# A change to a kernel

A Trainium2 kernel in raw Bass. Each change is traced through the code before it is run; then its result is given, and at the end why.

## The inputs

From the reference program:

~~~python
kernel_name = 'mk_adaln_d1_jaxref_r8_09df8c'
~~~

The reference program's inputs, by name, type and shape:

~~~text
L0_attn_x: float32 [32, 256, 128]
L0_attn_wq: float32 [128, 128]
L0_attn_wk: float32 [128, 128]
L0_attn_wv: float32 [128, 128]
L0_attn_wgq: float32 [128, 64]
L0_attn_wgk: float32 [128, 64]
L0_attn_wgv: float32 [128, 64]
L0_attn_r_out_w: float32 [64, 128]
L0_attn_gate_local_w: float32 [16, 8]
L0_attn_gate_remote_w: float32 [16, 8]
L0_attn_w_out: float32 [128, 128]
L0_ffn_gate_w1: float32 [128, 128]
L0_ffn_gate_b1: float32 [128]
L0_ffn_gate_w2: float32 [8, 128]
L0_ffn_gate_b2: float32 [8]
L0_ffn_W1: float32 [512, 128]
L0_ffn_b1: float32 [512]
L0_ffn_W2: float32 [128, 512]
L0_ffn_b2: float32 [128]
L0_ffn_TW1: float32 [8, 512, 128]
L0_ffn_Tb1: float32 [8, 512]
L0_ffn_TW2: float32 [8, 128, 512]
L0_ffn_Tb2: float32 [8, 128]
L0_c: float32 [32, 128]
L0_wmod: float32 [128, 768]
~~~

## The kernel

This version passes the check below. Parts that the changes do not touch are left out, as marked.

~~~python
from contextlib import ExitStack
import numpy as np
import concourse.bass as bass
from concourse import mybir
F32 = mybir.dt.float32
BF16 = mybir.dt.bfloat16
ALU = mybir.AluOpType
ACT = mybir.ActivationFunctionType
AX = mybir.AxisListType
P = 128
D = 128
H, HD = 16, 8
LH = 8
W = 32
NL = 64
E = 8
HALF = 2 * W
BIG = 1e30
def adaln_block(nc, ins, out):
    x_d = ins["L0_attn_x"]
    B, S, _ = x_d.shape
    F = ins["L0_ffn_W1"].shape[0]
    T = S // P
    NB = S // W
    BT = P // W
    POOL = S // NL
    G = H // 4
    LG = LH // 4
    J = P // E
    GB = 8
    NG = B // GB
# ... lines 32 to 38 stand in the diff
        def sem(name):
            return ctx.enter_context(nc.semaphore(name))
        SB = [ctx.enter_context(nc.psum_tensor(f"SB{k}", [P, 512], F32)) for k in range(4)]
        WB = [ctx.enter_context(nc.psum_tensor(f"WB{k}", [P, 512], F32)) for k in range(4)]
        wq, wk = sb("wq", [P, D]), sb("wk", [P, D])
        wv = sb("wv", [P, D])
        wgq, wgk = sb("wgq", [P, NL]), sb("wgk", [P, NL])
        wgv = sb("wgv", [P, NL])
        r_out = sb("r_out", [P, T, D])
        w_out_half = sb("w_out_half", [P, D])
# ... lines 49 to 53 left out
        PT = sb("PT", [P, G * 2 * S + 2 * P])
        PT_sum = sb("PT_sum", [P, G, S])
        wmod = PT[:, 0:6 * D]
        W1 = PT[:, 6 * D:6 * D + F].rearrange("p (c h) -> p c h", c=F // P)
        W2 = PT[:, 6 * D + F:6 * D + 2 * F]
        gate_w1, gate_w2, ga_row = (PT[0:n, 6 * D + 2 * F + k * P:6 * D + 2 * F + (k + 1) * P]
                                    for k, n in enumerate((P, E, B)))
        gate_col = sb("gate_col", [P, 2])
        gate_w1T, gate_w2T = sb("gate_w1T", [P, D]), sb("gate_w2T", [P, E])
        gate_b1, gate_b2 = sb("gate_b1", [P, 1]), sb("gate_b2", [E, 1])
        b1_col, b2_col = sb("b1_col", [P, FC]), sb("b2_col", [P, 1])
        tb1, tb2 = sb("tb1", [E, F]), sb("tb2", [E, D])
        W1T, W2T = sb("W1T", [P, F]), sb("W2T", [P, FC, D])
        TW1 = sb("TW1", [P, F // J, D])
        TW2 = sb("TW2", [P, D // J, F])
# ... lines 69 to 78 stand in the diff
        wait_carrier = sb("wait_carrier", [1, 1])
        minus_half, eps_row = sb("minus_half", [P, T]), sb("eps_row", [P, T])
        siluT = sb("siluT", [P, B])
        saT, ca1T, sbT, cb1T, gbT = (sb(n, [P, B]) for n in ("saT", "ca1T", "sbT", "cb1T", "gbT"))
        GA = sb("GA", [P, B * D])
# ... lines 84 to 86 left out
        st_a, st_d = sb("st_a", [P, T, 6]), sb("st_d", [P, T, 6])
        mv_a, mv_d = sb("mv_a", [P, T, 2]), sb("mv_d", [P, T, 2])
        ve_a, ve_d = sb("ve_a", [P, T]), sb("ve_d", [P, T])
        rstd_a, rstd_d = sb("rstd_a", [P, T]), sb("rstd_d", [P, T])
        xn_a, xn_d = sb("xn_a", [P, T, D]), sb("xn_d", [P, T, D])
        hT, hpT = sb("hT", [P, S]), sb("hpT", [P, NL])
# ... lines 93 to 98 left out
        GQT, GKT = sb("GQT", [P, S]), sb("GKT", [NL, NL])
        GKBD = sb("GKBD", [P, LH, NL])
        V_rows = sb("V_rows", [P, T, D])
        VBD = sb("VBD", [P, NB, 4, HD * G])
        GVBD = sb("GVBD", [P, 2, LG, W])
# ... lines 104 to 112 stand in the diff
        gT = sb("gT", [E, B])
        e_rows = sb("e_rows", [E, E, J])
        Gd = sb("Gd", [P, NG * J * GB])
# ... lines 116 to 122 stand in the diff
         wqT_ready, attn_w_ready, gate_w_done, gate_w_ready, masks_ready, wT_done, wT_ready) = (sem(n) for n in (
             "mod_loaded", "attn_loaded", "w_loaded", "tw_loaded", "x_loaded", "mask_ready", "zeros_ready",
             "head_ready", "silu_exp", "silu_ready", "siluT_done", "siluT_ready", "mod_done", "mod_ready",
             "ga_ready", "ga_stored", "ga_loaded", "wqT_done", "wqT_ready", "attn_w_ready", "gate_w_done",
             "gate_w_ready", "masks_ready", "wT_done", "wT_ready"))
        (stat_a, aggr_a, eps_a, rstd_a_s, xn_a_s, xT_done, hT_ready, hp_ready, qk_done, qt_ready, km_ready,
         k_ready, pts_ready, gqk_done, gq_ready, gkbd_ready) = (sem(n) for n in (
             "stat_a", "aggr_a", "eps_a", "rstd_a_s", "xn_a_s", "xT_done", "hT_ready", "hp_ready", "qk_done",
             "qt_ready", "km_ready", "k_ready", "pts_ready", "gqk_done", "gq_ready", "gkbd_ready"))
        (s_ready, mx_ready, s_sub, p_ready, gv_done, gvbd_ready, v_done, vrows_ready, v_stored, vbd_loaded,
         ls_ready, lmx_ready,
         ls_sub, pl_ready, gates_done, tg_ready) = (sem(n) for n in (
# ... lines 135 to 144 stand in the diff
                             "hid_done", "hid_summed"))
# ... lines 146 to 151 stand in the diff
                ap = ap.unsqueeze(a)
            return ap.to_broadcast(shape)
        def at_least(eng, s, value):
            if not isinstance(value, int) or value > 0:
                eng.wait_ge(s, value)
        def bank_free(eng, it, *users):
            for lag, s, per, n in users:
                b = it - lag
                if isinstance(it, int) and not 0 <= b < B:
                    continue
                at_least(eng, s, per * b + n)
                return
        def pipeline(eng, step, after=None):
            for it in range(4):
                step(it)
# ... lines 167 to 174 left out
        def has(it, lag):
            return not isinstance(it, int) or 0 <= it - lag < B
# ... lines 177 to 201 left out
        def _(sp):
            def load_x(b):
                sp.dma_start(x_all[:, bass.ds(b * S, S)].rearrange("p (t d) -> p t d", t=T),
                             x_d[bass.ds(b, 1)].rearrange("b (t p) d -> p (b t) d", p=P)).then_inc(x_loaded, 16)
            def load(weights, loaded):
                for dst, src in weights:
                    sp.dma_start(dst[:] if not isinstance(dst, bass.AP) else dst, src).then_inc(loaded, 16)
# ... lines 209 to 211 left out
            def step(it):
                if has(it, 0):
                    sp.wait_ge(x_loaded, 16 * (it + 1))
                    if not isinstance(it, int) or it + 1 < B:
                        load_x(it + 1)
# ... lines 217 to 227 stand in the diff
            step(1)
            step(2)
            with sp.Fori(3, B - 1) as it:
# ... lines 231 to 236 stand in the diff
                    sp.dma_start(out[bass.ds(g * GB + j, 1)].rearrange("b (t p) d -> p (b t) d", p=P),
                                 o_sb[j % 2][:].rearrange("p (t d) -> p t d", t=T)).then_inc(stored[j % 2], 16)
            for k in range(2):
                sp.wait_ge(stored[k], 16 * B // 2)
        @block.gpsimd
        def _(pool):
# ... lines 243 to 248 left out
            nc.gpsimd.memset(r_out[:], 0.0).then_inc(zeros_ready, 1)
# ... lines 250 to 253 left out
            nc.gpsimd.memset(VBD[:], 0.0).then_inc(pv_done, 1)
# ... lines 255 to 259 left out
            def inv_std(b, aggr, mv, ve, eps, rstd, rstd_s):
                pool.wait_ge(aggr, T * (b + 1))
                nc.gpsimd.tensor_tensor(ve[:], mv[:, :, 1], eps_row[:], ALU.add).then_inc(eps, 1)
                pool.wait_ge(eps, b + 1)
                nc.gpsimd.tensor_tensor(rstd[:], ve[:], minus_half[:], ALU.pow).then_inc(rstd_s, 1)
            def step(it):
                if has(it, 1):
                    b = it - 1
                    pool.wait_ge(k_ready, b + 1)
                    nc.gpsimd.tensor_tensor(KM[:, :, W:KW], bc(K_ch[:], [P, 4, S], 1), bc(bd_scale[:], [P, 4, S], 2), ALU.mult
                                            ).then_inc(km_ready, 1)
                if has(it, 0):
                    inv_std(it, aggr_a, mv_a, ve_a, eps_a, rstd_a, rstd_a_s)
                if has(it, 4):
                    inv_std(it - 4, aggr_d, mv_d, ve_d, eps_d, rstd_d, rstd_d_s)
                if has(it, 2):
                    b = it - 2
                    both = PT[:, 0:G * 2 * S].rearrange("p (g k s) -> p g k s", g=G, k=2)
                    for i in range(2):
                        pool.wait_ge(pt_copied, 4 * b + 2 * (i + 1))
                        pair = slice(2 * i, 2 * i + 2)
                        nc.gpsimd.tensor_tensor(PT_sum[:, pair, :], both[:, pair, 0, :], both[:, pair, 1, :], ALU.add
                                                ).then_inc(pts_ready, 1)
                if has(it, 1):
                    b = it - 1
                    pool.wait_ge(gq_ready, 2 * (b + 1))
                    nc.gpsimd.tensor_tensor(GKBD[0:NL], bc(GKT[:], [NL, LH, NL], 1),
                                            bc(head[0:NL, 0:LH], [NL, LH, NL], 2), ALU.mult).then_inc(gkbd_ready, 1)
                if has(it, 3):
                    b = it - 3
                    pool.wait_ge(yga_ready, b + 1)
                    xb = x_all[:, bass.ds(b * S, S)]
                    nc.gpsimd.tensor_tensor(xb, xb, y_ga[:], ALU.add).then_inc(x1_ready, 1)
                if has(it, 2):
                    b = it - 2
                    pool.wait_ge(ag_ready, b + 1)
                    pool.wait_ge(remg_ready, b + 1)
                    at_least(pool, y_done, b)
                    nc.gpsimd.tensor_tensor(attT[:], a_gated[:], rem_g[:], ALU.add).then_inc(att_ready, 1)
            def after(it):
                if it == 0:
                    pool.wait_ge(head_ready, 1)
                if it == 1:
# ... lines 303 to 305 left out
                    pool.dma_start(GA[:], bc(ga_dram.rearrange("b d -> (b d)"), [P, B * D], 0)).then_inc(ga_loaded, 16)
# ... lines 307 to 311 left out
        def _(act):
            act.wait_ge(mod_loaded, N_MOD)
            nc.scalar.activation(silu_a[:], c_rows[:], ACT.Exp, scale=-1.0).then_inc(silu_exp, 1)
            act.wait_ge(siluT_done, 1)
            nc.scalar.copy(siluT[:], WB[1][:, 0:B]).then_inc(siluT_ready, 1)
# ... lines 317 to 319 left out
            def step(it):
                if has(it, 1):
# ... lines 322 to 324 left out
                    nc.scalar.copy(K_ch[:], WB[0][:, S:2 * S]).then_inc(k_ready, 1)
                    nc.scalar.copy(QT[:], WB[0][:, 0:S]).then_inc(qt_ready, 1)
                if has(it, 2):
                    probs(it - 2, 1)
                if has(it, 1):
                    act.wait_ge(gqk_done, b + 1)
                    nc.scalar.activation(GQT[0:NL], WB[1][0:NL, 0:S], ACT.Copy, scale=SCALE / POOL).then_inc(gq_ready, 1)
                    nc.scalar.copy(GKT[:], WB[1][0:NL, S:S + NL]).then_inc(gq_ready, 1)
                if has(it, 2):
                    probs(it - 2, 2)
                if has(it, 1):
# ... lines 336 to 338 left out
                    nc.scalar.copy(V_rows[:].rearrange("p t n -> p (t n)"), WB[3][:, 0:T * D]).then_inc(vrows_ready, 1)
                if has(it, 2):
                    probs(it - 2, 3)
                if has(it, 2):
# ... lines 343 to 345 left out
                    act.wait_ge(lpt_done, 2 * b + 1)
                    nc.scalar.copy(PL[:, :, 0:S].rearrange("p g (t s) -> p t g s", t=T),
                                   WB[0][:].rearrange("p (t g s) -> p t g s", t=T, g=LG)).then_inc(lpt_copied, 1)
                    act.wait_ge(lpt_done, 2 * b + 2)
                    nc.scalar.copy(PL[:, :, S:S + P],
                                   WB[1][:, 0:2 * P].rearrange("p (g s) -> p g s", g=LG)).then_inc(lpt_copied, 1)
                    for q in range(4):
                        act.wait_ge(pt_done, 4 * b + (q + 1))
                        nc.scalar.copy(PT[:, q * 2 * S:(q + 1) * 2 * S], SB[q][:]).then_inc(pt_copied, 1)
                if has(it, 4):
                    b = it - 4
                    act.wait_ge(x2T_done, b + 1)
                    nc.scalar.activation(h2T[:, bass.ds(b * S, S)], SB[0][:, 0:S], ACT.Identity,
                                         scale=cb1T[:, bass.ds(b, 1)], bias=sbT[:, bass.ds(b, 1)]).then_inc(h2T_ready, 1)
                    act.wait_ge(hid_done, b + 1)
                    nc.scalar.activation(SB[1][:, 0:S], SB[1][:, 0:S], ACT.Relu, bias=gate_b1[:],
                                         accum_out=hsum[:, bass.ds(b, 1)]).then_inc(hid_summed, 1)
                if has(it, 0):
                    act.wait_ge(xT_done, it + 1)
                    at_least(act, hp_ready, it)
                    if isinstance(it, int) and it == 0:
                        act.wait_ge(mod_ready, 4)
                    nc.scalar.activation(hT[:], SB[0][:, 0:S], ACT.Identity, scale=ca1T[:, bass.ds(it, 1)],
                                         bias=saT[:, bass.ds(it, 1)]).then_inc(hT_ready, 1)
                if has(it, 1):
                    b = it - 1
                    for t, pl in ((0, PlA), (1, PlB)):
# ... lines 373 to 391 stand in the diff
                    act.wait_ge(wT_done, 2)
                    nc.scalar.copy(W2T[:].rearrange("p c h -> p (c h)"), WB[3][:]).then_inc(wT_ready, 1)
                    act.wait_ge(wT_done, 3)
                    nc.scalar.copy(gate_w1T[:], WB[3][:, 0:P]).then_inc(wT_ready, 1)
                    nc.scalar.copy(gate_w2T[:], WB[3][:, P:P + E]).then_inc(wT_ready, 1)
            pipeline(act, step, after)
# ... lines 398 to 407 left out
        def _(dve):
            n = [0]
            chain = sem("setup_chain")
            def beside(ins_):
                n[0] += 1
                ins_.then_inc(chain, 1)
            def then(ins_):
                beside(ins_)
                dve.wait_ge(chain, n[0])
# ... lines 417 to 419 left out
            nc.vector.tensor_tensor(silu_b[:], silu_c[:], c_rows[:], ALU.mult).then_inc(silu_ready, 1)
# ... lines 421 to 426 left out
            def modulation():
                dve.wait_ge(mod_done, 1)
                for dst, k, add in ((saT, 0, 0.0), (ca1T, 1, 1.0), (sbT, 2, 0.0), (cb1T, 3, 1.0)):
                    nc.vector.tensor_scalar(dst[:], WB[0][:, k * B:(k + 1) * B], add, None, ALU.add).then_inc(mod_ready, 1)
            def stats(src, st, stat, mv, aggr, b):
                for t in range(T):
                    nc.vector.bn_stats(st[:, t, :], src[:, t * D:(t + 1) * D]).then_inc(stat, 1)
                dve.wait_ge(stat, T * (b + 1))
# ... lines 435 to 446 left out
            def lowered(b, k):
                dve.wait_ge(mx_ready, 4 * b + (k + 1))
                at_least(dve, pt_done, 4 * b + (k - 3))
                nc.vector.tensor_tensor(Pr[:, k, :].rearrange("p (w h c) -> p h w c", w=2, h=8),
                                        SB[k][:].rearrange("p (h w c) -> p h w c", w=2, h=8),
                                        bc(mx[:, k, :], [P, 8, 2, W], 2, 2), ALU.subtract).then_inc(s_sub, 1)
# ... lines 453 to 457 left out
            def latent_lowered(b, t, pl, m):
                dve.wait_ge(lmx_ready, 2 * b + (t + 1))
                at_least(dve, lpt_done, 2 * b)
                nc.vector.tensor_tensor(pl[:].rearrange("p k (h n) -> p h k n", n=W),
                                        WB[1 - t][:, 0:LH * m].rearrange("p (h k n) -> p h k n", h=LH, n=W),
                                        bc(lmx[:, t, :], [P, LH, m // W, W], 2, 2), ALU.subtract).then_inc(ls_sub, 1)
            def output_times_ga(b):
                dve.wait_ge(y_done, b + 1)
# ... lines 466 to 468 left out
                nc.vector.tensor_tensor(y_ga[:].rearrange("p (t d) -> p t d", t=T),
                                        WB[3][:, 0:S].rearrange("p (t d) -> p t d", t=T),
                                        bc(GA[:, bass.ds(b * D, D)], [P, T, D], 1), ALU.mult).then_inc(yga_ready, 1)
            def step(it):
# ... lines 473 to 481 left out
                if has(it, 0):
                    dve.wait_ge(rstd_a_s, it + 1)
                    at_least(dve, xT_done, it)
# ... lines 485 to 487 left out
                if has(it, 4):
                    b = it - 4
                    dve.wait_ge(rstd_d_s, b + 1)
                    at_least(dve, x2T_done, b)
                    normed(x_all[:, bass.ds(b * S, S)], mv_d, rstd_d, xn_d, xn_d_s)
# ... lines 493 to 502 stand in the diff
                    at_least(dve, lpv_done, b)
                    nc.vector.tensor_tensor(GVBD[:].rearrange("p k g (h d) -> p (k g) h d", h=4),
                                            bc(WB[1][:, 0:2 * LG * HD].rearrange("p (n d) -> p n d", d=HD), [P, 2 * LG, 4, HD], 2),
                                            bc(pool_bd[:].rearrange("p (h d) -> p h d", h=4), [P, 2 * LG, 4, HD], 1),
                                            ALU.mult).then_inc(gvbd_ready, 1)
                if has(it, 3) and not tail:
                    output_times_ga(it - 3)
# ... lines 510 to 536 stand in the diff
                        if k < 3:
                            maximum(b, k + 1)
                        lowered(b, k)
            def mixed_rows(g, m):
                dve.wait_ge(mix_done, g * 16 + (m + 1))
                psum = (WB if m < 8 else SB)[m % 4][:].rearrange("p (r b) -> p r b", b=GB)
                if m < 8:
                    dst = mW1[:, :, m * 64:(m + 1) * 64].rearrange("p b r -> p r b")
                    base = W1T[:, m * 64:(m + 1) * 64]
                else:
                    c, half = divmod(m - 8, 2)
                    dst = mW2[:, c, :, half * 64:half * 64 + 64].rearrange("p b r -> p r b")
                    base = W2T[:, c, half * 64:half * 64 + 64]
                nc.vector.tensor_tensor(dst, psum, bc(base, [P, 64, GB], 2), ALU.add).then_inc(mixed, 1)
            def experts(g0, g1, done):
# ... lines 552 to 561 stand in the diff
                                            bc(jmask[:], [P, J, GB], 2), ALU.mult).then_inc(g_ready, 1)
                dve.wait_ge(g_done, done + 3)
                for c in range(FC):
                    nc.vector.tensor_scalar(mb1T[:, c, cols], biases[:, c * n_b:(c + 1) * n_b], b1_col[:, c:c + 1], None,
                                            ALU.add).then_inc(g_ready, 1)
                then(nc.vector.tensor_scalar(mb2T[:, cols], biases[:, FC * n_b:(FC + 1) * n_b], b2_col[:], None, ALU.add))
                nc.vector.tensor_tensor(gmb2T[:, cols], mb2T[:, cols], gbT[:, cols], ALU.mult).then_inc(g_ready, 1)
            def after(it):
# ... lines 570 to 575 left out
                if it == 0:
                    dve.wait_ge(attn_loaded, N_ATTN)
                    beside(nc.vector.tensor_copy(wv[:].rearrange("p (h d g) -> p g h d", h=4, d=HD),
                                               wv_in[:].rearrange("p (g h d) -> p g h d", g=G, h=4)))
                    then(nc.vector.tensor_tensor(gate_cols[:, 0:2 * H].rearrange("p (k h) -> p k h", k=2), bc(head[:], [P, 2, H], 1),
                                                 bc(gate_col[:], [P, 2, H], 2), ALU.mult))
                    nc.vector.tensor_scalar(w_out_half[:], w_out[:], 0.5, None, ALU.mult).then_inc(attn_w_ready, 1)
                    for g, sign, size, dst in ((WB[2][0:B, 0:D], ga_sign, ga_abs, ga_row), (WB[2][:, P:P + B], gb_sign, gb_abs, gbT)):
                        then(nc.vector.tensor_scalar(sign[:], g, 0.0, 2.0, ALU.is_ge, ALU.mult))
                        then(nc.vector.scalar_tensor_tensor(size[:], sign[:], -1.0, g, ALU.add, ALU.mult))
                        then(nc.vector.tensor_scalar(size[:], size[:], 0.25, None, ALU.max))
                        then(nc.vector.scalar_tensor_tensor(dst[:], sign[:], -1.0, size[:], ALU.add, ALU.mult))
                    nc.vector.memset(wait_carrier[:], 0.0).then_inc(ga_ready, 1)
# ... lines 589 to 594 stand in the diff
                    beside(nc.vector.tensor_scalar(win_bf[:, 0:W], cur[:], -BIG, None, ALU.mult))
                    beside(nc.vector.tensor_scalar(win_bf[:, W:HALF], cur[:], 1.0, BIG, ALU.subtract, ALU.mult))
                    beside(nc.vector.memset(win_bf[:, HALF:HALF + W], -BIG))
                    beside(nc.vector.memset(KM[:, :, 0:W], 0.0))
                    then(nc.vector.tensor_reduce(one_row[:], ident[:].rearrange("p (k c) -> p c k", k=4), AX.X, ALU.add))
                    beside(nc.vector.tensor_copy(row_sel[:].rearrange("p (k c) -> p k c", k=4), bc(one_row[:], [P, 4, W], 1)))
                    beside(nc.vector.tensor_copy(GQT[NL:P, :].rearrange("p (n k) -> p n k", k=POOL), bc(ident[NL:P, NL:P], [NL, NL, POOL], 2)))
                    beside(nc.vector.tensor_scalar(GKBD[NL:P], bc(tri[NL:P, NL:P], [NL, LH, NL], 1), 1.0, BIG, ALU.subtract, ALU.mult))
                    beside(nc.vector.tensor_copy(e_rows[:], bc(ident[0:E, 0:E], [E, E, J], 2)))
                    then(nc.vector.tensor_reduce(jmask[:], ident[:].rearrange("p (e j) -> p j e", j=J), AX.X, ALU.add))
                    nc.vector.memset(wait_carrier[:], 0.0).then_inc(masks_ready, 1)
            pipeline(dve, step, after)
            def out_row(g, j):
# ... lines 608 to 610 left out
                nc.vector.tensor_tensor(o_sb[j % 2][:], SB[2 + j % 2][:, 0:S], x_all[:, bass.ds((g * GB + j) * S, S)],
                                        ALU.add).then_inc(o_ready, 1)
            def group(g, last):
                for m in range(8, 16):
                    mixed_rows(g, m)
                for j in range(GB):
# ... lines 617 to 619 left out
                    nc.vector.tensor_scalar(fT[j % 2][:], SB[j % 2][:, 0:S], gbT[:, bass.ds(g * GB + j, 1)],
                                            gmb2T[:, bass.ds(g * GB + j, 1)], ALU.mult, ALU.add).then_inc(fT_ready, 1)
# ... lines 622 to 634 left out
        def _(pe):
            mm = nc.tensor.matmul
# ... lines 637 to 643 left out
            mm(WB[2][0:B, 0:D], siluT[:], wmod[:, 2 * D:3 * D], start=True, stop=True).then_inc(mod_done, 1)
# ... lines 645 to 681 left out
            def projections(it):
                b = it - 1
                pe.wait_ge(hT_ready, b + 1)
                bank_free(pe, it, (2, ls_sub, 2, 2))
                mm(WB[0][:, S:2 * S], wk[:], hT[:], start=True, stop=True)
                mm(WB[0][:, 0:S], wq[:], hT[:], start=True, stop=True).then_inc(qk_done, 1)
                pe.wait_ge(hp_ready, b + 1)
                bank_free(pe, it, (2, ls_sub, 2, 1))
                mm(WB[1][0:NL, 0:S], wgq[:], hT[:], start=True, stop=True)
                mm(WB[1][0:NL, S:S + NL], wgk[:], hpT[:], start=True, stop=True).then_inc(gqk_done, 1)
                bank_free(pe, it, (3, remg_ready, 1, 1), (2, vrows_ready, 1, 1))
# ... lines 693 to 695 left out
                    pe.wait_ge(wT_ready, 4)
                for t in range(T):
                    last = mm(WB[3][:, t * D:(t + 1) * D], hT[:, t * P:(t + 1) * P], wv[:], start=True, stop=True)
                last.then_inc(v_done, 1)
# ... lines 700 to 708 stand in the diff
                pe.wait_ge(qt_ready, b + 1)
# ... lines 710 to 716 stand in the diff
                for g in range(G):
                    rows = slice(W * g, W * g + W)
                    mm(SB[g][:].rearrange("p (n j) -> p n j", j=HALF), row_sel[rows, :],
                       bc(win_bf[rows, 0:HALF], [W, 8, HALF], 1), start=True, stop=False, skip_group_check=True)
                for g in range(G):
                    rows = slice(W * g, W * g + W)
                    mm(SB[g][0:W, 0:4 * HALF].rearrange("p (h j) -> p h j", h=4)[:, :, 0:W], row_sel[rows, 0:W],
                       bc(win_bf[rows, HALF:HALF + W], [W, 4, W], 1), start=False, stop=False, skip_group_check=True)
                for t in range(T):
                    for q in range(BT):
                        blk = BT * t + q
                        for g in range(G):
                            rows = slice(W * g, W * g + W)
                            last = mm(SB[g][W * q:W * q + W, 4 * HALF * t:4 * HALF * (t + 1)].rearrange("p (h j) -> p h j", h=4),
                                      QT[rows, W * blk:W * blk + W], KM[rows, :, W * blk:W * blk + HALF],
                                      start=False, stop=True, skip_group_check=True)
                            if blk == NB - 1:
                                last.then_inc(s_ready, 1)
            def probs_T(it):
                b = it - 2
                for q in range(4):
                    pe.wait_ge(p_ready, 4 * b + (q + 1))
                    for k in range(4):
                        before, t = divmod(k, 2)
                        o = (1 - before) * S + t * P
                        last = nc.tensor.transpose(SB[q][:, k * P:(k + 1) * P], Pr[:, q, o:o + P], ident[:])
                    last.then_inc(pt_done, 1)
            def latent_T(it):
                b = it - 2
                pe.wait_ge(pl_ready, 2 * (b + 1))
                bank_free(pe, it, (1, qt_ready, 1, 1))
                for g in range(LG):
                    nc.tensor.transpose(WB[0][:, g * P:(g + 1) * P], PlA[:, 0, g * P:(g + 1) * P], ident[:])
                for g in range(LG):
                    last = nc.tensor.transpose(WB[0][:, (2 + g) * P:(3 + g) * P], PlB[:, 0, g * P:(g + 1) * P], ident[:])
                last.then_inc(lpt_done, 1)
                bank_free(pe, it, (1, gq_ready, 2, 2))
                for g in range(LG):
                    last = nc.tensor.transpose(WB[1][:, g * P:(g + 1) * P], PlB[:, 1, g * P:(g + 1) * P], ident[:])
                last.then_inc(lpt_done, 1)
            def values(it):
# ... lines 758 to 790 stand in the diff
                wgv_h = wgv[:].rearrange("p (g h d) -> p g h d", g=LG, h=4)
                for k in range(2):
                    for h in range(4):
                        last = mm(WB[1][W * h:W * h + W, k * 16:(k + 1) * 16].rearrange("p (g d) -> p g d", g=LG),
                                  hpT[:, k * W:(k + 1) * W], wgv_h[:, :, h, :], start=True, stop=True)
                last.then_inc(gv_done, 1)
            def latent_scores(it):
# ... lines 798 to 800 left out
                for t, m in ((0, W), (1, NL)):
                    if t == 0:
                        pe.wait_ge(gvbd_ready, b + 1)
                    else:
                        bank_free(pe, it, (2, remn_ready, 1, 1), (1, qt_ready, 1, 1))
                    mm(WB[1 - t][:, 0:8 * m].rearrange("p (h j) -> p h j", h=8), GQT[:, t * P:(t + 1) * P],
                       GKBD[:, :, 0:m], start=True, stop=True).then_inc(ls_ready, 1)
            def step(it):
# ... lines 809 to 816 left out
                if has(it, 3):
                    b = it - 3
                    pe.wait_ge(att_ready, b + 1)
                    bank_free(pe, it, (1, vrows_ready, 1, 1))
                    for t in range(T):
                        last = mm(WB[3][:, t * P:(t + 1) * P], attT[:, t * P:(t + 1) * P], w_out_half[:], start=True,
                                  stop=True)
                    last.then_inc(y_done, 1)
                if has(it, 4):
                    pe.wait_ge(xn_d_s, T * (it - 4 + 1))
                    bank_free(pe, it, (2, pt_copied, 4, 1), (5, h2T_ready, 1, 1))
                    for t in range(T):
                        last = nc.tensor.transpose(SB[0][:, t * P:(t + 1) * P], xn_d[:, t, :], ident[:])
# ... lines 830 to 840 stand in the diff
                if has(it, 4):
                    b = it - 4
                    pe.wait_ge(h2T_ready, b + 1)
                    bank_free(pe, it, (2, pt_copied, 4, 2), (5, hid_summed, 1, 1))
                    mm(SB[1][:, 0:S], gate_w1T[:], h2T[:, bass.ds(b * S, S)], start=True, stop=True
                       ).then_inc(hid_done, 1)
                if has(it, 0):
                    pe.wait_ge(xn_a_s, T * (it + 1))
                    bank_free(pe, it, (4, h2T_ready, 1, 1), (2, pt_copied, 4, 1), (1, hT_ready, 1, 1))
# ... lines 850 to 855 stand in the diff
            def experts(g0, g1, ready):
# ... lines 857 to 868 stand in the diff
                    mm(biases[:, c * n_b:(c + 1) * n_b], tb1[:, c * P:(c + 1) * P], gT[:, cols], start=True, stop=True)
                mm(biases[:, FC * n_b:(FC + 1) * n_b], tb2[:], gT[:, cols], start=True, stop=True).then_inc(g_done, 1)
            def after(it):
                if it == B + 1:
                    pe.wait_ge(tg_ready, B)
                    experts(0, 1, 0)
                if it == B + 2:
                    pe.wait_ge(tw_loaded, N_TW)
                    pe.wait_ge(g_ready, N_G0)
                    pe.wait_ge(yga_ready, B)
# ... lines 879 to 887 left out
                if it == 0:
                    pe.wait_ge(attn_loaded, N_ATTN)
                    nc.tensor.transpose(SB[1][:, 0:D], wq[:], ident[:]).then_inc(wqT_done, 1)
                    pe.wait_ge(wqT_ready, 1)
                    pe.wait_ge(attn_w_ready, 1)
                    mm(SB[2][:, 0:2 * H], wqT, gate_cols[:, 0:2 * H], start=True, stop=True).then_inc(gate_w_done, 1)
                if it == 1:
                    pe.wait_ge(w_loaded, N_W)
                    pe.wait_ge(vrows_ready, 1)
# ... lines 897 to 905 left out
                    nc.tensor.transpose(WB[3][:, P:P + E], gate_w2, ident[0:E, 0:E]).then_inc(wT_done, 1)
# ... lines 907 to 953 left out
~~~

## The check

Each version is built for the chip and then run in the instruction-level simulator with its race detector on. The run must end, and the outputs must be finite and agree with the reference within bounds. A version can fail by a data race, a semaphore race, a deadlock, NaN or inf, wrong values, a read of memory that it has not written, or a refusal by the build. The simulator fills memory that was never written with NaN and refuses most reads of bytes that still belong to an earlier tile.

## Change 1, to the kernel above

~~~diff
--- before.py
+++ after.py
@@ -32,7 +32,9 @@
     FC = F // P
     KW = S + W
     SCALE = float(HD) ** -0.5
+    CQ = S // 4
     N_VBD = 16 * 4
+    N_X = 16 * 4
     with ExitStack() as ctx:
         def sb(name, shape, dt=F32):
             return ctx.enter_context(nc.sbuf_tensor(name, shape, dt))
@@ -69,10 +71,11 @@
         ident = sb("ident", [P, P])
         quad = sb("quad", [P, 4])
         ones_bd = sb("ones_bd", [P, W])
+        quadG, quadL = sb("quadG", [P, G, W]), sb("quadL", [P, LG, W])
         pool_bd = sb("pool_bd", [P, W])
         head = sb("head", [P, H])
         jmask = sb("jmask", [P, J])
-        gate_w = sb("gate_w", [P, 2, D])
+        gate_w = sb("gate_w", [P, 2 * H])
         cur = sb("cur", [P, W])
         win_bf = sb("win_bf", [P, HALF + W], BF16)
         row_sel = sb("row_sel", [P, P], BF16)
@@ -104,9 +107,10 @@
         mx, lmx = sb("mx", [P, 4, 8]), sb("lmx", [P, T, LH])
         PlA, PlB = sb("PlA", [P, 1, LH * W]), sb("PlB", [P, 2, LH * W])
         PL = sb("PL", [P, LG, S + P])
-        tg = sb("tg", [P, 2, S])
-        rden, a_loc, a_gated = sb("rden", [P, S]), sb("a_loc", [P, S]), sb("a_gated", [P, S])
-        rlden, rem_n = sb("rlden", [P, P]), sb("rem_n", [P, P])
+        tg_c, den_c, lat_c = sb("tg_c", [P, CQ]), sb("den_c", [P, CQ]), sb("lat_c", [P, CQ])
+        loc_c = sb("loc_c", [P, CQ])
+        tg_x, loc_x, a_gated = sb("tg_x", [P, S]), sb("loc_x", [P, S]), sb("a_gated", [P, S])
+        lat_x, rem_n = sb("lat_x", [P, P]), sb("rem_n", [P, P])
         rem_g = sb("rem_g", [P, S])
         attT = sb("attT", [P, S])
         y_ga = sb("y_ga", [P, S])
@@ -116,7 +120,7 @@
         mb1T, mb2T, gmb2T = sb("mb1T", [P, FC, B]), sb("mb2T", [P, B]), sb("gmb2T", [P, B])
         mW2 = GA[:].rearrange("p (c b h) -> p c b h", c=FC, b=GB)
         u = [Pr[:, 2 * k:2 * k + 2, :].rearrange("p a (c s) -> p (a c) s", s=S) for k in range(2)]
-        fT = [rden, a_loc]
+        fT = [loc_x, tg_x]
         o_sb = [attT, y_ga]
         (mod_loaded, attn_loaded, w_loaded, tw_loaded, x_loaded, mask_ready, zeros_ready, head_ready, silu_exp,
          silu_ready, siluT_done, siluT_ready, mod_done, mod_ready, ga_ready, ga_stored, ga_loaded, wqT_done,
@@ -135,10 +139,10 @@
              "s_ready", "mx_ready", "s_sub", "p_ready", "gv_done", "gvbd_ready", "v_done", "vrows_ready", "v_stored",
              "vbd_loaded",
              "ls_ready", "lmx_ready", "ls_sub", "pl_ready", "gates_done", "tg_ready"))
-        (pt_done, pt_copied, lpt_done, lpt_copied, pv_done, rden_ready, a_ready, ag_ready, lpv_done, rlden_ready,
+        (pt_done, pt_copied, lpt_done, lpt_copied, pv_done, den_ready, loc_ready, ag_ready, lpv_done, lat_ready,
          remn_ready, rem_done, remg_ready, att_ready, y_done, yga_ready, x1_ready) = (sem(n) for n in (
-             "pt_done", "pt_copied", "lpt_done", "lpt_copied", "pv_done", "rden_ready", "a_ready", "ag_ready",
-             "lpv_done", "rlden_ready", "remn_ready", "rem_done", "remg_ready", "att_ready", "y_done",
+             "pt_done", "pt_copied", "lpt_done", "lpt_copied", "pv_done", "den_ready", "loc_ready", "ag_ready",
+             "lpv_done", "lat_ready", "remn_ready", "rem_done", "remg_ready", "att_ready", "y_done",
              "yga_ready", "x1_ready"))
         (stat_d, aggr_d, eps_d, rstd_d_s, xn_d_s, x2T_done, h2T_ready, hid_done, hid_summed) = (
             sem(n) for n in ("stat_d", "aggr_d", "eps_d", "rstd_d_s", "xn_d_s", "x2T_done", "h2T_ready",
@@ -146,6 +150,7 @@
         (g_done, g_ready, mix_done, mixed, ffn1_done, gelu_done, ffn2_done, fT_ready, fin_done, o_ready) = (
             sem(n) for n in ("g_done", "g_ready", "mix_done", "mixed", "ffn1_done", "gelu_done", "ffn2_done",
                              "fT_ready", "fin_done", "o_ready"))
+        tgx_loaded, locx_loaded, latx_loaded = (sem(n) for n in ("tgx_loaded", "locx_loaded", "latx_loaded"))
         stored = [sem(f"stored{k}") for k in range(2)]
         def bc(ap, shape, *axes):
             for a in axes:
@@ -217,11 +222,31 @@
                 if has(it, 1):
                     sp.wait_ge(vrows_ready, it)
                     sp.dma_start(v_dram.rearrange("(t p) h n -> p t (h n)", p=P), V_rows[:]).then_inc(v_stored, 16)
+                if has(it, 2):
+                    b = it - 2
+                    sp.wait_ge(lat_ready, b + 1)
+                    for c in range(4):
+                        t, n = divmod(c, 2)
+                        sp.dma_start(lat_x[NL * t:NL * t + NL, n * CQ:(n + 1) * CQ],
+                                     bc(lat_c[W * c:W * c + LH, :], [LH, HD, CQ], 1)).then_inc(latx_loaded, 16)
+                if has(it, 1):
                     sp.wait_ge(v_stored, 16 * it)
                     sp.wait_ge(pv_done, it)
                     for h in range(4):
                         sp.dma_start(VBD[W * h:W * h + W, :, h, :], v_dram[:, h, :].rearrange("(k c) n -> c k n", c=W)
                                      ).then_inc(vbd_loaded, 16)
+                if has(it, 2):
+                    b = it - 2
+                    sp.wait_ge(loc_ready, b + 1)
+                    for c in range(4):
+                        sp.dma_start(loc_x[:, c * CQ:(c + 1) * CQ], bc(loc_c[W * c:W * c + H, :], [H, HD, CQ], 1)
+                                     ).then_inc(locx_loaded, 16)
+                if has(it, 1):
+                    b = it - 1
+                    sp.wait_ge(tg_ready, b + 1)
+                    for c in range(4):
+                        sp.dma_start(tg_x[:, c * CQ:(c + 1) * CQ], bc(tg_c[W * c + H:W * c + 2 * H, :], [H, HD, CQ], 1)
+                                     ).then_inc(tgx_loaded, 16)
             step(0)
             sp.wait_ge(zeros_ready, 1)
             load(rest_w, w_loaded)
@@ -231,6 +256,7 @@
                 step(it)
             step(B - 1)
             step(B)
+            step(B + 1)
             with sp.Fori(0, NG) as g:
                 for j in range(GB):
                     sp.wait_ge(o_ready, g * GB + (j + 1))
@@ -373,19 +399,17 @@
                         act.wait_ge(ls_sub, 2 * b + (t + 1))
                         nc.scalar.activation(pl[:], pl[:], ACT.Exp).then_inc(pl_ready, 1)
                     act.wait_ge(gates_done, b + 1)
-                    at_least(act, ag_ready, b)
+                    at_least(act, loc_ready, b)
+                    at_least(act, tgx_loaded, N_X * b)
                     at_least(act, remg_ready, b)
-                    nc.scalar.activation(tg[:].rearrange("p k s -> p (k s)"), WB[2][:], ACT.Tanh, scale=0.5
-                                         ).then_inc(tg_ready, 1)
+                    nc.scalar.activation(tg_c[:], WB[2][:, S:S + CQ], ACT.Tanh, scale=0.5).then_inc(tg_ready, 1)
                     probs(b, 0)
             def after(it):
                 if it == 0:
                     act.wait_ge(wqT_done, 1)
                     nc.scalar.copy(wqT, SB[1][:, 0:D]).then_inc(wqT_ready, 1)
                     act.wait_ge(gate_w_done, 1)
-                    for k in range(2):
-                        nc.scalar.copy(gate_w[:, k, :].rearrange("p (h d) -> p h d", d=HD),
-                                       bc(SB[2][:, k * H:(k + 1) * H], [P, H, HD], 2)).then_inc(gate_w_ready, 1)
+                    nc.scalar.copy(gate_w[:], SB[2][:, 0:2 * H]).then_inc(gate_w_ready, 1)
                 if it == 1:
                     act.wait_ge(wT_done, 1)
                     nc.scalar.copy(W1T[:], WB[3][:]).then_inc(wT_ready, 1)
@@ -493,10 +517,9 @@
                 if has(it, 2):
                     b = it - 2
                     dve.wait_ge(lpv_done, b + 1)
-                    nc.vector.reciprocal(rlden[:], WB[0][:, P:2 * P]).then_inc(rlden_ready, 1)
-                    dve.wait_ge(rlden_ready, b + 1)
-                    at_least(dve, rem_done, b)
-                    nc.vector.tensor_tensor(rem_n[:], WB[0][:, 0:P], rlden[:], ALU.mult).then_inc(remn_ready, 1)
+                    at_least(dve, latx_loaded, N_X * b)
+                    at_least(dve, remn_ready, b)
+                    nc.vector.reciprocal(lat_c[:], WB[0][:, P:P + CQ]).then_inc(lat_ready, 1)
                 if has(it, 1):
                     b = it - 1
                     dve.wait_ge(gv_done, b + 1)
@@ -510,27 +533,35 @@
                 if has(it, 2):
                     b = it - 2
                     dve.wait_ge(pv_done, b + 2)
-                    nc.vector.reciprocal(rden[:], SB[2][:, S:2 * S]).then_inc(rden_ready, 1)
-                    dve.wait_ge(rden_ready, b + 1)
-                    nc.vector.tensor_tensor(a_loc[:], SB[2][:, 0:S], rden[:], ALU.mult).then_inc(a_ready, 1)
+                    nc.vector.reciprocal(den_c[:], WB[2][:, S + CQ:S + 2 * CQ]).then_inc(den_ready, 1)
+                    dve.wait_ge(den_ready, b + 1)
+                    dve.wait_ge(tg_ready, b + 1)
+                    at_least(dve, locx_loaded, N_X * b)
+                    at_least(dve, ag_ready, b)
+                    nc.vector.scalar_tensor_tensor(loc_c[:], tg_c[:], 1.0, den_c[:], ALU.add, ALU.mult).then_inc(loc_ready, 1)
+                    dve.wait_ge(latx_loaded, N_X * (b + 1))
+                    at_least(dve, rem_done, b)
+                    nc.vector.tensor_tensor(rem_n[:], WB[0][:, 0:P], lat_x[:], ALU.mult).then_inc(remn_ready, 1)
                 if has(it, 0):
                     dve.wait_ge(hT_ready, it + 1)
                     nc.vector.tensor_reduce(hpT[:], hT[:].rearrange("p (n k) -> p n k", k=POOL), AX.X, ALU.add
                                             ).then_inc(hp_ready, 1)
-                if has(it, 2):
-                    b = it - 2
-                    dve.wait_ge(a_ready, b + 1)
-                    dve.wait_ge(tg_ready, b + 1)
-                    at_least(dve, att_ready, b)
-                    nc.vector.scalar_tensor_tensor(a_gated[:], tg[:, 0, :], 1.0, a_loc[:], ALU.add, ALU.mult).then_inc(ag_ready, 1)
-                    dve.wait_ge(rem_done, b + 1)
-                    nc.vector.scalar_tensor_tensor(rem_g[:], tg[:, 1, :], 1.0, WB[3][:, 0:S], ALU.add, ALU.mult
-                                                   ).then_inc(remg_ready, 1)
                 if has(it, 1):
                     b = it - 1
                     for t, pl, m in latent_tiles:
                         latent_maximum(b, t, m)
                     latent_lowered(b, *latent_tiles[0])
+                if has(it, 2):
+                    b = it - 2
+                    dve.wait_ge(locx_loaded, N_X * (b + 1))
+                    at_least(dve, att_ready, b)
+                    nc.vector.tensor_tensor(a_gated[:], WB[2][:, 0:S], loc_x[:], ALU.mult).then_inc(ag_ready, 1)
+                    dve.wait_ge(rem_done, b + 1)
+                    dve.wait_ge(tgx_loaded, N_X * (b + 1))
+                    nc.vector.scalar_tensor_tensor(rem_g[:], tg_x[:], 1.0, WB[3][:, 0:S], ALU.add, ALU.mult
+                                                   ).then_inc(remg_ready, 1)
+                if has(it, 1):
+                    b = it - 1
                     maximum(b, 0)
                     latent_lowered(b, *latent_tiles[1])
                     for k in range(4):
@@ -552,10 +583,11 @@
                 cols = slice(g0 * GB, g1 * GB)
                 n_b = (g1 - g0) * GB
                 dve.wait_ge(g_done, done + 1)
-                nc.vector.tensor_scalar(gT[:, cols], WB[2][0:E, 0:n_b] if g0 == 0 else SB[0][0:E, 0:n_b], 1.0 / S,
+                bank = WB[1][:] if g0 == 0 else SB[0][:]
+                nc.vector.tensor_scalar(gT[:, cols], bank[0:E, 0:n_b], 1.0 / S,
                                         gate_b2[:], ALU.mult, ALU.add).then_inc(g_ready, 1)
                 dve.wait_ge(g_done, done + 2)
-                rows, biases = (WB[2], SB[3]) if g0 == 0 else (SB[1], SB[2])
+                rows, biases = (WB[1], SB[3]) if g0 == 0 else (SB[1], SB[2])
                 for g in range(g0, g1):
                     nc.vector.tensor_tensor(Gd[:, g * J * GB:(g + 1) * J * GB].rearrange("p (j b) -> p j b", j=J),
                                             bc(rows[:, (g - g0) * GB:(g - g0 + 1) * GB], [P, J, GB], 1),
@@ -589,6 +621,14 @@
                     dve.wait_ge(mask_ready, 6)
                     then(nc.vector.tensor_copy(ones_bd[:].rearrange("p (h d) -> p h d", h=4), bc(quad[:], [P, 4, HD], 2)))
                     then(nc.vector.tensor_scalar(pool_bd[:], ones_bd[:], 1.0 / POOL, None, ALU.mult))
+                    beside(nc.vector.memset(quadG[:], 0.0))
+                    then(nc.vector.memset(quadL[:], 0.0))
+                    for g in range(G):
+                        beside(nc.vector.tensor_copy(quadG[:, g, :].rearrange("p (k r) -> p k r", k=2)[:, :, 4 * g:4 * g + 4],
+                                                     bc(quad[:], [P, 2, 4], 1)))
+                    for g in range(LG):
+                        beside(nc.vector.tensor_copy(quadL[:, g, :].rearrange("p (k r) -> p k r", k=4)[:, :, 4 * g:4 * g + 4],
+                                                     bc(quad[:], [P, 4, 4], 1)))
                     then(nc.vector.tensor_tensor(tri4[:].rearrange("p (k c) -> p k c", k=4), tri[:].rearrange("p (k c) -> p k c", k=4),
                                                  bc(quad[:], [P, 4, W], 2), ALU.mult))
                     then(nc.vector.tensor_reduce(cur[:], tri4[:].rearrange("p (k c) -> p c k", k=4), AX.X, ALU.add))
@@ -700,9 +740,9 @@
                 bank_free(pe, it, (2, tg_ready, 1, 1))
                 if isinstance(it, int) and it == 1:
                     pe.wait_ge(ga_ready, 1)
-                    pe.wait_ge(gate_w_ready, 2)
-                for k in range(2):
-                    last = mm(WB[2][:, k * S:(k + 1) * S], gate_w[:, k, :], hT[:], start=True, stop=True)
+                    pe.wait_ge(gate_w_ready, 1)
+                for c in range(4):
+                    last = mm(WB[2][W * c:W * c + W, S:S + CQ], gate_w[:], hT[:, c * CQ:(c + 1) * CQ], start=True, stop=True)
                 last.then_inc(gates_done, 1)
             def scores(it):
                 b = it - 1
@@ -710,7 +750,7 @@
                 pe.wait_ge(km_ready, b + 1)
                 bank_free(pe, it, (0, hT_ready, 1, 1), (4, h2T_ready, 1, 1))
                 bank_free(pe, it, (4, hid_summed, 1, 1), (2, pt_copied, 4, 2))
-                bank_free(pe, it, (2, a_ready, 1, 1))
+                bank_free(pe, it, (2, pt_copied, 4, 3))
                 bank_free(pe, it, (2, pt_copied, 4, 4))
                 if isinstance(it, int) and it == 1:
                     pe.wait_ge(masks_ready, 1)
@@ -758,33 +798,40 @@
                 b = it - 2
                 pe.wait_ge(pt_copied, 4 * (b + 1))
                 pe.wait_ge(vbd_loaded, N_VBD * (b + 1))
+                bank_free(pe, it, (3, ag_ready, 1, 1))
                 for kb in range(NB):
                     for g in range(G):
                         o = g * 2 * S + kb * W
                         if kb < NB - 1:
                             pt = PT[:, o:o + 2 * (S + W)].rearrange("p (k s) -> p k s", k=2)[:, :, 0:W]
-                            dst = SB[2][W * g:W * g + W, kb * W:kb * W + HALF].rearrange("p (k s) -> p k s", k=2)
+                            dst = WB[2][W * g:W * g + W, kb * W:kb * W + HALF].rearrange("p (k s) -> p k s", k=2)
                         else:
-                            pt, dst = PT[:, o:o + W], SB[2][W * g:W * g + W, kb * W:kb * W + W]
+                            pt, dst = PT[:, o:o + W], WB[2][W * g:W * g + W, kb * W:kb * W + W]
                         mm(dst, VBD[:, kb].rearrange("p h (d g) -> p g (h d)", g=G)[:, g, :], pt, start=(kb == 0),
                            stop=(kb == NB - 1), skip_group_check=True)
                 pe.wait_ge(pts_ready, T * (b + 1))
                 for g in range(G):
-                    last = mm(SB[2][W * g:W * g + W, S:2 * S], ones_bd[:], PT_sum[:, g, :], start=False, stop=True,
-                              skip_group_check=True)
+                    for c in range(4):
+                        last = mm(WB[2][W * c:W * c + W, S + CQ:S + 2 * CQ], quadG[:, g, :], PT_sum[:, g, c * CQ:(c + 1) * CQ],
+                                  start=False, stop=(g == G - 1), skip_group_check=True)
                 last.then_inc(pv_done, 1)
             def latent_values(it):
                 b = it - 2
                 pe.wait_ge(lpt_copied, 2 * (b + 1))
                 pe.wait_ge(gvbd_ready, b + 1)
-                for den in range(2):
-                    for k in range(2):
-                        for t in range(k, T):
-                            for g in range(LG):
-                                q = (LG * t + g) * W
-                                last = mm(WB[0][q:q + W, den * P:(den + 1) * P], ones_bd[:] if den else GVBD[:, k, g, :],
-                                          PL[:, g, (t + k) * P:(t + k + 1) * P], start=(den == 0 and k == 0),
-                                          stop=(k == t), skip_group_check=True)
+                for k in range(2):
+                    for t in range(k, T):
+                        for g in range(LG):
+                            q = (LG * t + g) * W
+                            mm(WB[0][q:q + W, 0:P], GVBD[:, k, g, :], PL[:, g, (t + k) * P:(t + k + 1) * P],
+                               start=(k == 0), stop=(k == t), skip_group_check=True)
+                for k in range(2):
+                    for g in range(LG):
+                        for t in range(T - 1, k - 1, -1):
+                            for n in range(2):
+                                q, o = (2 * t + n) * W, (t + k) * P + n * CQ
+                                last = mm(WB[0][q:q + W, P:P + CQ], quadL[:, g, :], PL[:, g, o:o + CQ], start=False,
+                                          stop=(k == t and g == LG - 1), skip_group_check=True)
                 last.then_inc(lpv_done, 1)
             def latent_value_rows(it):
                 bank_free(pe, it, (2, lpt_copied, 2, 2), (1, gq_ready, 2, 2))
@@ -830,11 +877,6 @@
                     last.then_inc(x2T_done, 1)
                 if has(it, 2):
                     values(it)
-                    pe.wait_ge(remn_ready, it - 2 + 1)
-                    bank_free(pe, it, (3, yga_ready, 1, 1), (1, vrows_ready, 1, 1))
-                    for t in range(T):
-                        last = mm(WB[3][:, t * P:(t + 1) * P], r_out[:, t, :], rem_n[:], start=True, stop=True)
-                    last.then_inc(rem_done, 1)
                 if isinstance(it, int) and it == B + 3:
                     for m in range(2, 4):
                         mix(0, m)
@@ -850,6 +892,12 @@
                     for t in range(T):
                         last = nc.tensor.transpose(SB[0][:, t * P:(t + 1) * P], xn_a[:, t, :], ident[:])
                     last.then_inc(xT_done, 1)
+                if has(it, 2):
+                    pe.wait_ge(remn_ready, it - 2 + 1)
+                    bank_free(pe, it, (3, yga_ready, 1, 1), (1, vrows_ready, 1, 1))
+                    for t in range(T):
+                        last = mm(WB[3][:, t * P:(t + 1) * P], r_out[:, t, :], rem_n[:], start=True, stop=True)
+                    last.then_inc(rem_done, 1)
                 if has(it, 1):
                     latent_scores(it)
                     scores(it)
@@ -857,12 +905,12 @@
                 cols = slice(g0 * GB, g1 * GB)
                 n_b = (g1 - g0) * GB
                 pe.wait_ge(hid_summed, g1 * GB)
-                bank = WB[2] if g0 == 0 else SB[0]
+                bank = WB[1][:] if g0 == 0 else SB[0][:]
                 mm(bank[0:E, 0:n_b], gate_w2T[:], hsum[:, cols], start=True, stop=True).then_inc(g_done, 1)
                 if g1 == NG:
                     ffn1(0, 0)
                 pe.wait_ge(g_ready, ready + 1)
-                rows, biases = (WB[2], SB[3]) if g0 == 0 else (SB[1], SB[2])
+                rows, biases = (WB[1], SB[3]) if g0 == 0 else (SB[1], SB[2])
                 mm(rows[:, 0:n_b], e_rows[:].rearrange("e k j -> e (k j)"), gT[:, cols], start=True, stop=True
                    ).then_inc(g_done, 1)
                 for c in range(FC):
~~~

### Trace

1. Hunks in order.
- Constants: `CQ = S // 4`, `N_X = 64`.
- New `quadG` [P,G,W], `quadL` [P,LG,W]; `gate_w` becomes [P,32].
- `tg`, `rden`, `a_loc`, `rlden` give way to `tg_c`, `den_c`, `lat_c`, `loc_c` [P,CQ], `tg_x`, `loc_x` [P,S], `lat_x` [P,P]; `fT = [loc_x, tg_x]`.
- Semaphores renamed `den_ready`, `loc_ready`, `lat_ready`; new `tgx_loaded`, `locx_loaded`, `latx_loaded`.
- SP step: three groups of four broadcast SBUF→SBUF DMAs; `step(B + 1)` added.
- ACT: tanh reads `WB[2][:, S:S+CQ]` into `tg_c`; `at_least(act, ag_ready, b)` replaced by `loc_ready` and `tgx_loaded` waits; one `gate_w` copy.
- DVE: reciprocals into `lat_c` (WB[0]) and `den_c` (WB[2]); `loc_c`, `rem_n`; `a_gated` now reads `WB[2][:, 0:S]`, and it and `rem_g` move later; `experts` WB[2]→WB[1]; `quadG`/`quadL` setup.
- PE: gate matmuls per quadrant; `scores` waits `pt_copied` 3; `values` moves SB[2]→WB[2] with an `ag_ready` wait; `latent_values` uses `quadL`; the `rem` matmul moves later; `experts` WB[2]→WB[1].

2. Shapes. `SB[q][:]` copies into `PT[:, q*2*S:(q+1)*2*S]`, so S = 256, T = 2, NB = 8, CQ = 64, G = 4, LG = 2. WB[2] is one bank: PV output in columns 0:256, gates 256:320, denominators 320:384. All fit in 512.

3. Accumulation bits in `values`. At kb = 0 the `start=True` matmul for g covers quadrant g. The Trainium skill, "PSUM — Partial Sum Buffer", states that this clears the bits of the whole bank on the written quadrants and leaves the data. So the denominator matmul with g = 0, `start=False`, overwrites columns 320:384 and g = 1..3 add. The gate data at 256:320 stays intact. In `latent_values`, k = 0 starts quadrants q = 0, 32, 64, 96, so columns 128:192 of WB[0] are overwritten first and then summed. Quadrants 2 and 3 (t = 1) get k = 0 and k = 1 for both g. The sums are right.

4. Layouts. Row r of `quadG[:, g, :]` output holds head r mod 16, so `den_c` rows 0:16 of each quadrant match local gates in `tg_c` rows 0:16. The DMA source `loc_c[W*c:W*c+H]` repeated HD times fills 128 partitions in order h*8+d. For `lat_x`, c = 2t+n gives partitions 64t:64t+64 and columns 64n:64n+64, matching `q = (LG*t+g)*W`. Each source steps partitions in dim 0 only, with a zero step after. All of `lat_c`, `den_c`, `tg_c` is written, since the matmuls cover 128 partitions. `quadG`/`quadL` are zeroed before `then`, and later `then` calls precede `masks_ready`.

5. DMA counts. Each group adds 64. Is `tgx_loaded >= 64*(b+1)` met by a later batch? Batch b+1 needs `tg_ready` b+2, and that tanh waits `remg_ready` b+1, after the read of `tg_x`. `locx_loaded`: `loc_c` for b waits `ag_ready` b. `latx_loaded`: `lat_c` for b waits `remn_ready` b. One batch is in flight per semaphore, and the same waits guard overwrites of `tg_x`, `loc_x`, `lat_x`. `step(B + 1)` supplies b = B-1 for `lat_x` and `loc_x`; `step(B)` supplies the last `tg_x`.

6. Deadlock search, trip it = 2. SP waits `vrows_ready` 2 (ACT, early), then `lat_ready` 1. That reciprocal needs `lpv_done` 1, from `latent_values`, which waits only `lpt_copied` and `gvbd_ready` 1. SP then waits `pv_done` 2, from `values(2)`, which needs `vbd_loaded` 64 from trip 1. DVE `rem_n` needs `latx_loaded` 64, already issued. SP then waits `loc_ready` 1, and `tg_ready` 2, whose tanh needs `remg_ready` 1; `rem_g` needs `rem_done` 1, and PE issues that before `latent_scores`. DVE's `latent_maximum` ahead of `a_gated` needs `ls_ready`, which needs `remn_ready` 1, already given. No cycle appears in the printed lines.

7. Who touches WB[2] now, at trip it = 3? PE `projections(3)` writes gates for batch 2 at 256:320. PE `values(3)` writes 0:256 and 320:384 for batch 1. DVE reads 320:384, then 0:256 in `a_gated` for batch 1. ACT's tanh for batch 2 reads 256:320. The order of the calls in PE's step stands in lines left out.

8. `values(3)` against earlier readers. `bank_free(pe, it, (3, ag_ready, 1, 1))` waits `ag_ready` 1, the `a_gated` of trip 2. `pt_copied >= 8` comes from ACT copies of trip 3, which need `pt_done`, hence `p_ready` 5 from `probs(1, 0)`, issued on ACT after the tanh of trip 2. Gates in `projections(3)` also waited `tg_ready` 2. The tanh of trip 3 waits `loc_ready` 2, after `pv_done` 3, so it follows `values(3)`. These close.

9. Tanh against `a_gated`, trip 3. The tanh (b = 2) waits `gates_done` 3, `loc_ready` 2, `tgx_loaded` 128, `remg_ready` 2. `remg_ready` reaches 2 with `rem_g` of batch 1, in DVE trip 3, issued after `a_gated` of batch 1. The chain: `rem_g` follows `a_gated` on the DVE queue, which the same skill page calls strict FIFO, but `rem_g` carries no wait on `ag_ready`. The removed wait was `ag_ready` b. The increment fires on completion of `rem_g`, the later instruction in that in-order queue; both are reads, so a conflict here is unlikely though not guarded by a semaphore of its own.

10. Gates of trip 3 against `a_gated` of trip 2 (batch 0, `WB[2][:, 0:S]`). The gate wait is `bank_free(pe, it, (2, tg_ready, 1, 1))`: `tg_ready` 2, the tanh of trip 2, which waited `remg_ready` 1. Also `projections(3)` waits `(3, remg_ready, 1, 1)` = `remg_ready` 1 before WB[3]. The ordering again runs through `rem_g` and rests on DVE queue order behind `a_gated`; the bytes are disjoint, only the bank is shared. `den_c` read of trip 2 is covered by `loc_ready` 1 via the tanh.

11. `experts(0, 1)` on WB[1], PE `after(B+1)`. Last WB[1] readers: ACT's `PL` copy for b = B-1, covered by `lpt_copied` 2B waited in `latent_values(B+1)`; `GVBD` and `latent_lowered` of trip B, covered through `gvbd_ready` and `pl_ready`. The second matmul waits `g_ready` after the `gT` read. `mixed_rows` later uses WB[0..3]; the `mix` waits are left out, with `g_ready` N_G0 printed. `mix` onto WB[2] must follow `a_gated` of batch B-1: `after(B+2)` waits `yga_ready` B, which follows `att_ready` and `ag_ready` B.

12. Remaining moves. SB[2] in `scores` now waits `pt_copied` 4b'+3, its last reader. The `rem` matmul keeps both waits; the `y` matmul of trip it+1 waits `att_ready`, after `rem_g`. `den_c` rewrite at b follows `pv_done` b+2, which needs `vbd_loaded`, issued by SP only after... the previous trip's `pv_done`; `values` waits `ag_ready` b, after `locx_loaded` and so `loc_ready` b. Closed. `gate_w_ready` drops to 1 on both sides. `fT` reuse follows all DMAs, since `a_gated` and `rem_g` waited for them. SBUF use shrinks or stays: `gate_w`, `tg` shrink.

13. Weighing. No certain fault was found. The riskiest new access is `a_gated` reading `WB[2][:, 0:S]` beside gate writes and the tanh read in the same bank; it is closed by `at_least(act, remg_ready, b)` and `bank_free(pe, it, (3, remg_ready, 1, 1), ...)` through DVE queue order. A bank conflict report there, or a refusal of the broadcast DMA shape, is possible but not shown. The forecast is a pass.

Verdict before the run: it passes the check (chance of passing: 62 in 100).

### Result

The version passed the check.

## Why change 1 passed

A near version failed with a data race:

~~~text
PsumBankConflict: PSUM bank conflict (core 0): DVE READ(WB2) and the earlier PE WRITE(WB2) both use PSUM bank 6, partitions 0-31, and nothing orders them: the earlier instruction is PE instruction #5036 and engine DVE is only synchronized with PE instructions through #5032.
Prior Instruction I-2976 :  PE Matmult wait:S[hid_summed]>=8 out=[dt.float32@WB2_set+384:[[512, 8], [1, 8]]] in=[dt.float32@hsum_set:[[32, 128], [1, 8]], dt.float32@gate_w2T_set:[[8, 128], [1, 8]]] start_tensor_calc=True stop_tensor_calc=True tile_size=(128, 32) tile_position=(0, 0)  update:S[g_done]++1
[cut]
~~~

From that version to this one (the hunks that bear on the fault; 6 others are left out):

~~~diff
--- before.py
+++ after.py
@@ -584,9 +584,9 @@
                 n_b = (g1 - g0) * GB
                 dve.wait_ge(g_done, done + 1)
-                bank = WB[2][:, S + 2 * CQ:] if g0 == 0 else SB[0][:]
+                bank = WB[1][:] if g0 == 0 else SB[0][:]
                 nc.vector.tensor_scalar(gT[:, cols], bank[0:E, 0:n_b], 1.0 / S,
                                         gate_b2[:], ALU.mult, ALU.add).then_inc(g_ready, 1)
                 dve.wait_ge(g_done, done + 2)
-                rows, biases = (WB[2][:, S + 2 * CQ:], SB[3]) if g0 == 0 else (SB[1], SB[2])
+                rows, biases = (WB[1], SB[3]) if g0 == 0 else (SB[1], SB[2])
                 for g in range(g0, g1):
                     nc.vector.tensor_tensor(Gd[:, g * J * GB:(g + 1) * J * GB].rearrange("p (j b) -> p j b", j=J),
@@ -906,10 +906,10 @@
                 n_b = (g1 - g0) * GB
                 pe.wait_ge(hid_summed, g1 * GB)
-                bank = WB[2][:, S + 2 * CQ:] if g0 == 0 else SB[0][:]
+                bank = WB[1][:] if g0 == 0 else SB[0][:]
                 mm(bank[0:E, 0:n_b], gate_w2T[:], hsum[:, cols], start=True, stop=True).then_inc(g_done, 1)
                 if g1 == NG:
                     ffn1(0, 0)
                 pe.wait_ge(g_ready, ready + 1)
-                rows, biases = (WB[2][:, S + 2 * CQ:], SB[3]) if g0 == 0 else (SB[1], SB[2])
+                rows, biases = (WB[1], SB[3]) if g0 == 0 else (SB[1], SB[2])
                 mm(rows[:, 0:n_b], e_rows[:].rearrange("e k j -> e (k j)"), gT[:, cols], start=True, stop=True
                    ).then_inc(g_done, 1)
~~~

The place most likely to break is the tail. `values` now writes WB[2], so `a_gated` reads `WB[2][:, 0:S]` as late as trip B + 1. PE's `after` runs `experts(0, 1, 0)` at `it == B + 1` behind `tg_ready` B and `hid_summed` 8. Before the change, `tg_ready` B was enough, because the tanh was the last printed reader of WB[2] in the loop. It does not cover `a_gated`.

The near version used `WB[2][:, S + 2 * CQ:]`. The message names that matmul: I-2976, `WB2_set+384`, where 384 = 256 + 2·64. The DVE read is not printed. It is likely `a_gated` of batch B − 1, since the `den_c` read precedes `remn_ready` B, which PE had already waited for.

The deciding rule is in the message and in the Trainium skill, "PSUM — Partial Sum Buffer": two engines must be ordered per bank and quadrant, even on disjoint columns.

`bank = WB[1][:] if g0 == 0 else SB[0][:]` and the matching `rows` line avoid the conflict. WB[1]'s last reader, ACT's copy into `PL`, is covered by `pe.wait_ge(lpt_copied, 2 * (b + 1))` in `latent_values`, whose call stands in left-out lines. Chip behaviour: not run.

The trace in hindsight. Step 11 decided it by showing WB[1] free for `experts(0, 1)`. It never asked why WB[2] had to be left, and step 13 ranked the in-loop accesses above this tail.

Step 9 is false in "both are reads, so a conflict here is unlikely". The PSUM page of the Trainium skill states that a ScalarE read and a VectorE read of one bank and quadrant collide. `at_least(act, remg_ready, b)` covers it, and so does the earlier `act.wait_ge(ls_sub, 2 * b + (t + 1))` at t = 1, since DVE issues that `latent_lowered` after `a_gated`.

The run settles two doubts for the build and the simulator only: no bank conflict is reported for `a_gated`, and the broadcast DMA shape is accepted. Steps 6, 7, 8 and 11 rested on left-out lines: PE's call order, `probs` and the `mix` waits.

To carry over. When a change gives a PSUM bank a new or later reader, list every other user of that bank, epilogue code included, and check that its waits cover the new reader's last trip. Free columns in the same bank and quadrant do not replace that wait.
